# A change to a kernel

A Trainium2 kernel in raw Bass. Each change is traced through the code before it is run; then its result is given, and at the end why.

## The inputs

From the reference program:

~~~python
kernel_name = 'mk_dlrm_tower_d1_rec_r8_8f63c8'
~~~

The reference program's inputs, by name, type and shape:

~~~text
r_dense_features: float32 [2048, 128]
ids: int32 [2048, 26]
tbl_0: float32 [1250, 128]
tbl_1: float32 [1000, 128]
tbl_2: float32 [1250, 128]
tbl_3: float32 [12500, 128]
tbl_4: float32 [1250, 128]
tbl_5: float32 [1000, 128]
tbl_6: float32 [125000, 128]
tbl_7: float32 [1000, 128]
tbl_8: float32 [1250, 128]
tbl_9: float32 [1000, 128]
tbl_10: float32 [12500, 128]
tbl_11: float32 [1250, 128]
tbl_12: float32 [1250, 128]
tbl_13: float32 [1250, 128]
tbl_14: float32 [1250, 128]
tbl_15: float32 [1250, 128]
tbl_16: float32 [1250, 128]
tbl_17: float32 [1000, 128]
tbl_18: float32 [1250, 128]
tbl_19: float32 [1250, 128]
tbl_20: float32 [1000, 128]
tbl_21: float32 [1250, 128]
tbl_22: float32 [1000, 128]
tbl_23: float32 [12500, 128]
tbl_24: float32 [1000, 128]
tbl_25: float32 [1000, 128]
W_top1: float32 [607, 512]
b_top1: float32 [512]
W_top2: float32 [512, 256]
b_top2: float32 [256]
W_top3: float32 [256, 1]
~~~

## The kernel

This version passes the check below.

~~~python
from contextlib import ExitStack
import numpy as np
import concourse.bass as bass
from concourse import mybir
F32, F32R, I32 = mybir.dt.float32, mybir.dt.float32r, mybir.dt.int32
ALU = mybir.AluOpType
RELU = mybir.ActivationFunctionType.Relu
P = 128
BATCH, D, FEATURES = 2048, 128, 26
TILES = BATCH // P
PER_BLOCK = 4
BLOCKS = TILES // PER_BLOCK
LAST = BLOCKS - 1
COLS = PER_BLOCK * P
PER_HALF = 2
HALF_COLS = PER_HALF * P
VECTORS = FEATURES + 1
REACH = (VECTORS - 1) // 2
PAIRS = VECTORS * REACH
H1, H2 = 512, 256
LAYER1, LAYER2 = H1 // P, H2 // P
LOOKED_UP = {0: 1250, 1: 1000, 5: 1000, 7: 1000, 9: 1000, 17: 1000, 20: 1000, 22: 1000, 24: 1000, 25: 1000}
LOOK_FEATURES = list(LOOKED_UP)
ROW_FEATURES = [f for f in range(FEATURES) if f not in LOOKED_UP]
N_ROW, N_LOOK = len(ROW_FEATURES), len(LOOK_FEATURES)
LOOKS = BLOCKS * N_LOOK
SLOT_VECTORS = [0] + [f + 1 for f in ROW_FEATURES] + [f + 1 for f in LOOK_FEATURES]
LOOK_SLOT = 1 + N_ROW
ROWS_K = 125
ROWS_SPRAY = ROWS_K - ROWS_K % 16
CHUNKS = [LOOKED_UP[f] // ROWS_K for f in LOOK_FEATURES]
TABLE_PLACES = 4
HOT_PLACES = 20
ID_PLACES = 3
LOOK_PLACES = 15
SPLIT_AHEAD = 2
HIGH, LOW = range(2)
IN_GROUP = 4
N_GROUPS = N_ROW // IN_GROUP
IN_QUAD = 4
QUADS = P // IN_QUAD
SPAN = P // IN_QUAD
PER_BANK = 16
FILLS = QUADS // PER_BANK
WRAPPED = VECTORS + REACH
F_PER_K = P // REACH
K_PAIRS = F_PER_K * REACH
K_TILES = 1 + PAIRS // K_PAIRS
PAIR_SLICES = K_TILES - 1
STORES = 2
PAIR_LOADS = PAIR_SLICES * IN_QUAD
WEIGHT_LOADS = 7
SHORT_BANKS, LOOK_BANKS, OUT_BANKS = N_GROUPS, 2, 2
UNITS = [(m, 0, COLS) for m in range(LAST)] + [(LAST, 0, HALF_COLS), (LAST, HALF_COLS, HALF_COLS + P),
                                               (LAST, HALF_COLS + P, COLS)]
STORED = [(t, PER_HALF) for t in range(0, TILES - PER_HALF, PER_HALF)] + [(TILES - 2, 1), (TILES - 1, 1)]
OUTS = LAYER1 + LAYER2 + 1
FIRST, SECOND, THIRD = range(LAYER1), range(LAYER1, LAYER1 + LAYER2), LAYER1 + LAYER2
HALVES_AFTER = [6, 5, 5, 4]
FIRST_MOVES = [(0, 8), (8, N_LOOK)]
LOOKS_BEFORE_TURN = 4
def halves(s):
    c = CHUNKS[s % N_LOOK]
    return [range(c // 2), range(c // 2, c)]
def chunks_before(s):
    return s // N_LOOK * sum(CHUNKS) + sum(CHUNKS[:s % N_LOOK])
HALF_ENDS = [chunks_before(s) + part[-1] + 1 for s in range(LOOKS) for part in halves(s)]
def look_steps(half):
    s, h = divmod(half, 2)
    part = list(halves(s)[h])
    return [("look", s, part[:2]), ("look", s, part[2:])]
def out_steps(v):
    return ([("product", v, i, k) for i in FIRST for k in range(K_TILES)]
            + [("product", v, i, k) for i in SECOND for k in range(LAYER1)] + [("third", v)])
def matmuls(step):
    return 2 * len(step[2]) if step[0] == "look" else 2
def merge(looks, outs, spread):
    at = [(spread * (i + 0.5) / len(looks), 0, i) for i in range(len(looks))]
    at += [((i + 0.5) / len(outs), 1, i) for i in range(len(outs))]
    return [(looks, outs)[which][i] for _, which, i in sorted(at)]
def work_after(t):
    m, u = divmod(t, PER_BLOCK)
    if m == LAST:
        half = out_steps(LAST)
        return [out_steps(LAST - 1)[:12], out_steps(LAST - 1)[12:-1], half[:6],
                half[6:] + out_steps(LAST + 1) + out_steps(LAST + 2)][u]
    first = (m + 1) * 2 * N_LOOK + sum(HALVES_AFTER[:u])
    looks = [step for half in range(first, first + HALVES_AFTER[u]) for step in look_steps(half)]
    outs = out_steps(m - 1)[6 * u:6 * u + 6] if m > 0 else []
    return merge(looks, outs, 0.8 if u == PER_BLOCK - 1 else 1.0)
def steps_after(t):
    ahead = [("turn", t + 1, g) for g in range(N_GROUPS) if t + 1 < TILES]
    m, u = divmod(t, PER_BLOCK)
    if m > 1 and u == 0:
        ahead = out_steps(m - 2)[-1:] + ahead
    if t == TILES - 2:
        ahead = ahead + out_steps(LAST - 1)[-1:]
    return ahead + work_after(t)
STEPS = [steps_after(t) for t in range(TILES)]
START = [step for half in range(2 * N_LOOK) for step in look_steps(half)]
START[4 * LOOKS_BEFORE_TURN:4 * LOOKS_BEFORE_TURN] = [("turn", 0, g) for g in range(N_GROUPS)]
def done_in(steps):
    ends = []
    for step in steps:
        if step[0] == "turn":
            ends.append(step)
        elif step[0] == "look" and step[2][-1] == CHUNKS[step[1] % N_LOOK] - 1:
            ends.append(("look", step[1]))
        elif step[0] == "third":
            ends.append(("out", step[1], THIRD))
        elif step[0] == "product" and step[3] == (K_TILES if step[2] in FIRST else LAYER1) - 1:
            ends.append(("out", step[1], step[2]))
    return ends
ENDS = [done_in(steps) for steps in STEPS]
def looks_in(t):
    return [end[1] for end in ENDS[t] if end[0] == "look"]
def moves_by(t):
    return sum(len(move_parts(tile)) for tile in range(t + 1))
def move_parts(t):
    m, u = divmod(t, PER_BLOCK)
    wrap = -m * N_LOOK % LOOK_PLACES
    parts = FIRST_MOVES if u == 0 else [(0, N_LOOK)]
    cut = []
    for a, b in parts:
        cut += [(a, wrap), (wrap, b)] if a < wrap < b else [(a, b)]
    return cut
def out_number(v, i):
    return v * OUTS + i
def part_of(t):
    h = next(h for h, (first, tiles) in enumerate(STORED) if first <= t < first + tiles)
    return h, t - STORED[h][0]
def unit_parts(v):
    return [h for h, (first, _) in enumerate(STORED) if unit_of(first)[0] == v]
def unit_of(t):
    m, u = divmod(t, PER_BLOCK)
    v = next(v for v, (of, a, b) in enumerate(UNITS) if of == m and a <= u * P < b)
    return v, u - UNITS[v][1] // P
def unit_tiles(v):
    return (UNITS[v][2] - UNITS[v][1]) // P
def pair_rows():
    at = {}
    for a in range(VECTORS):
        for b in range(a + 1, VECTORS):
            at[a, b] = D + len(at)
    rows = []
    for f in range(VECTORS):
        for k in range(1, REACH + 1):
            pair = SLOT_VECTORS[f], SLOT_VECTORS[(f + k) % VECTORS]
            rows.append(at[min(pair), max(pair)])
    return rows
def build(nc, dense, ids, ids_by_feature, tables, W1, b1, W2, b2, W3, y):
    with ExitStack() as ctx:
        def sb(name, shape, dt=F32):
            return ctx.enter_context(nc.sbuf_tensor(name, shape, dt))
        def sem(name):
            return ctx.enter_context(nc.semaphore(name))
        def bank(name):
            return ctx.enter_context(nc.psum_tensor(name, [P, 512], F32))
        all_ids = sb("all_ids", [P, TILES, N_ROW], I32)
        spread_ids = sb("spread_ids", [P, ID_PLACES, COLS], I32)
        rows = sb("rows", [P, 2, N_ROW, D])
        whole_table, low_table, high_table = [], [], []
        for i in range(TABLE_PLACES):
            shape = [P, max(CHUNKS[s % N_LOOK] for s in range(i, LOOKS, TABLE_PLACES)), D]
            with nc.sbuf_tensor(f"whole_table{i}", shape, F32) as whole:
                pass
            whole_table.append(whole)
            low_table.append(sb(f"low_table{i}", shape, F32R))
            high_table.append(sb(f"high_table{i}", shape, F32R))
        table_parts = [high_table, low_table]
        one_hot = sb("one_hot", [P, HOT_PLACES, COLS], F32R)
        chunk_row = {c: sb(f"chunk_row{c}", [P, c]) for c in sorted(set(CHUNKS))}
        identity = sb("identity", [P, P])
        looked_up = sb("looked_up", [P, LOOK_PLACES, COLS])
        all_combined = sb("all_combined", [P, P * VECTORS + SPAN - VECTORS])
        combined = all_combined[:, 0:P * VECTORS].rearrange("d (p v) -> d p v", v=VECTORS)
        all_dots = sb("all_dots", [P, 2, VECTORS * PER_HALF * QUADS])
        dense_cols = sb("dense_cols", [P, 2, COLS])
        pairs = sb("pairs", [P, PAIR_SLICES, COLS])
        with nc.sbuf_tensor("w1_again", [P, H1], F32) as w1_again:
            pass
        hidden1 = sb("hidden1", [P, LAYER1, COLS])
        hidden2 = sb("hidden2", [P, LAYER2, PER_BLOCK, P])
        w1 = sb("w1", [P, K_TILES, H1])
        w2 = sb("w2", [P, LAYER1, H2])
        w3 = sb("w3", [P, LAYER2])
        bias1 = sb("bias1", [P, LAYER1])
        bias2 = sb("bias2", [P, LAYER2])
        y_sb = sb("y_sb", [P, TILES])
        block_scratch = [nc.dram_tensor(f"block_scratch{i}", (P, WRAPPED, PER_HALF * QUADS), F32).ap() for i in range(2)]
        last_scratch = [nc.dram_tensor(f"last_scratch{i}", (P, WRAPPED, STORED[2 * LAST + i][1] * QUADS), F32).ap()
                        for i in range(len(STORED) - 2 * LAST)]
        short_bank = [bank(f"short_bank{i}") for i in range(SHORT_BANKS)]
        look_bank = [bank(f"look_bank{i}") for i in range(LOOK_BANKS)]
        out_bank = [bank(f"out_bank{i}") for i in range(OUT_BANKS)]
        ids_loaded = sem("ids_loaded")
        spread_loaded = [sem(f"spread_loaded{i}") for i in range(ID_PLACES)]
        table_loaded = [sem(f"table_loaded{i}") for i in range(TABLE_PLACES)]
        table_high = sem("table_high")
        table_split = sem("table_split")
        weights_loaded = sem("weights_loaded")
        weights_folded = sem("weights_folded")
        identity_cleared = sem("identity_cleared")
        constants_ready = sem("constants_ready")
        gathered = [[sem(f"gathered{i}_{g}") for g in range(N_GROUPS)] for i in range(2)]
        dense_loaded = [sem(f"dense_loaded{i}") for i in range(2)]
        one_hot_ready = sem("one_hot_ready")
        half_done = sem("half_done")
        look_copied = sem("look_copied")
        look_moved = sem("look_moved")
        turned_done = sem("turned_done")
        even_copied = sem("even_copied")
        odd_copied = sem("odd_copied")
        dense_copied = sem("dense_copied")
        dots_done = sem("dots_done")
        dots_copied = sem("dots_copied")
        out_done = sem("out_done")
        out_copied = sem("out_copied")
        late_copied = sem("late_copied")
        scratch_stored = [sem(f"scratch_stored{i}") for i in range(5)]
        pairs_loaded = [sem(f"pairs_loaded{i}") for i in range(4)]
        y_stored = sem("y_stored")
        block = ctx.enter_context(nc.Block())
        ids_by_tile = ids.rearrange("(p t) f -> p t f", t=TILES)
        def fill_bank(b):
            return short_bank[N_GROUPS - FILLS + b]
        def group_views(t, g):
            slot = 1 + g * IN_GROUP
            return (combined[:, :, slot:slot + IN_GROUP],
                    short_bank[g][:].rearrange("d (s p) -> d p s", s=IN_GROUP))
        def landed(t, g):
            return gathered[t % 2][g], (t // 2 + 1) * 16 * IN_GROUP
        def part_stored(h):
            if h < 2 * LAST:
                return scratch_stored[h % 2], STORES * 16 * (h // 2 + 1)
            return scratch_stored[2 + h - 2 * LAST], STORES * 16
        def loaded(v):
            return pairs_loaded[max(0, v - LAST + 1)], PAIR_LOADS * len(unit_parts(v)) * 16 * (v + 1 if v < LAST else 1)
        def copied(n):
            return (out_copied, n + 1) if n < LAST * OUTS else (late_copied, n + 1 - LAST * OUTS)
        def dots_of(h):
            first, tiles = STORED[h]
            at = first % PER_HALF * VECTORS * QUADS
            return all_dots[:, first // PER_HALF % 2, at:at + VECTORS * tiles * QUADS].rearrange(
                "p (c q) -> p c q", c=VECTORS)
        def scratch_of(h):
            return block_scratch[h % 2] if h < 2 * LAST else last_scratch[h - 2 * LAST]
        def store_dots(h):
            to, of = scratch_of(h), dots_of(h)
            return [(to[:, 1:VECTORS, :], of[:, 1:VECTORS, :]), (to[:, VECTORS:WRAPPED, :], of[:, 0:REACH, :])]
        def load_pairs(v, h, k, j):
            first, tiles = STORED[h]
            u = first - UNITS[v][0] * PER_BLOCK - UNITS[v][1] // P
            to = pairs[0:K_PAIRS, k, UNITS[v][1]:UNITS[v][2]].rearrange("p (j q) -> p j q", j=IN_QUAD)
            step = WRAPPED + 1
            at = step * F_PER_K * k + 1
            of = scratch_of(h)[j * SPAN:(j + 1) * SPAN].rearrange("f g q -> (f g) q")[at:at + step * F_PER_K]
            of = of.rearrange("(f k) q -> f k q", k=step)[:, 0:REACH]
            return to[:, j, u * QUADS:(u + tiles) * QUADS], of
        def bias_and_place(v, i):
            m, a, b = UNITS[v]
            of = out_bank[out_number(v, i) % OUT_BANKS]
            if i in FIRST:
                return bias1[:, i:i + 1], hidden1[:, i, a:b], of[:, 0:b - a]
            o = i - LAYER1
            return (bias2[:, o:o + 1],
                    hidden2[:, o, a // P:b // P, :].rearrange("h u (i j) -> h j u i", j=IN_QUAD),
                    of[:, 0:b - a].rearrange("h (j u i) -> h j u i", j=IN_QUAD, u=unit_tiles(v)))
        def result_and_place(v):
            m, a, b = UNITS[v]
            return (y_sb[:, m * PER_BLOCK + a // P:m * PER_BLOCK + b // P],
                    out_bank[out_number(v, THIRD) % OUT_BANKS][:, a // P:b // P])
        @block.sync
        def _(sp):
            def load_dense(m):
                if m > 1:
                    sp.wait_ge(out_done, out_number(m - 2, LAYER1))
                    sp.wait_ge(dense_copied, (m - 1) * PER_BLOCK)
                sp.dma_start(dense_cols[:, m % 2, :], dense[:, m * COLS:(m + 1) * COLS]).then_inc(dense_loaded[m % 2], 16)
            def load_ids(s):
                m, n = divmod(s, N_LOOK)
                i = s % ID_PLACES
                sp.dma_start(spread_ids[:, i, :], ids_by_feature[m:m + 1, n, :].to_broadcast([P, COLS])).then_inc(
                    spread_loaded[i], 16)
            def load_table(s):
                n, i = s % N_LOOK, s % TABLE_PLACES
                t = tables[LOOK_FEATURES[n]].rearrange("(p c) d -> p c d", c=CHUNKS[n])
                for a, b in ((0, ROWS_SPRAY), (ROWS_SPRAY, ROWS_K)):
                    sp.dma_start(whole_table[i][a:b, 0:CHUNKS[n], :], t[a:b]).then_inc(table_loaded[i], 16)
            def load_ahead(s):
                if s + ID_PLACES < LOOKS:
                    sp.wait_ge(one_hot_ready, 2 * (s + 1))
                    load_ids(s + ID_PLACES)
                if s + TABLE_PLACES < LOOKS:
                    sp.wait_ge(half_done, 2 * (s + 1))
                    load_table(s + TABLE_PLACES)
            def load_weights():
                sp.dma_start(w1[:, 0, :], W1[0:D, :]).then_inc(weights_loaded, 16)
                sp.dma_start(w1_again[:], W1[D + PAIRS:D + PAIRS + D, :]).then_inc(weights_loaded, 16)
                sp.dma_start(w1[0:K_PAIRS, 1:K_TILES, :],
                             W1[D:D + PAIRS, :].rearrange("(k p) n -> p k n", p=K_PAIRS)).then_inc(weights_loaded, 16)
                sp.dma_start(w2[:], W2.rearrange("(k p) n -> p k n", p=P)).then_inc(weights_loaded, 16)
                with nc.allow_non_contiguous_dma(reason="a few hundred words of biases, once"):
                    sp.dma_start(w3[:], W3.rearrange("(k p) o -> p (k o)", p=P)).then_inc(weights_loaded, 16)
                    sp.dma_start(bias1[:], b1.rearrange("(k p) -> p k", p=P)).then_inc(weights_loaded, 16)
                    sp.dma_start(bias2[:], b2.rearrange("(k p) -> p k", p=P)).then_inc(weights_loaded, 16)
            def store_part(h, stores):
                sp.wait_ge(dots_copied, sum(STORED[h]) * FILLS)
                if h > 1 and h % 2 == 0 and h < 2 * LAST:
                    sp.wait_ge(*loaded(h // 2 - 1))
                for to, of in store_dots(h)[0:stores]:
                    sp.dma_start(to, of).then_inc(part_stored(h)[0], 16)
            def load_part(h, samples):
                v = unit_of(STORED[h][0])[0]
                sp.wait_ge(*part_stored(h))
                if v > 0:
                    sp.wait_ge(out_done, out_number(UNITS[v][0] - 1, LAYER1))
                for j in samples:
                    for k in range(PAIR_SLICES):
                        to, of = load_pairs(v, h, k, j)
                        sp.dma_start(to, of).then_inc(loaded(v)[0], 16)
            sp.dma_start(all_ids[:], ids_by_tile).then_inc(ids_loaded, 16)
            for s in range(ID_PLACES):
                load_ids(s)
                load_table(s)
            for s in range(ID_PLACES, TABLE_PLACES):
                load_table(s)
            load_dense(0)
            load_dense(1)
            for s in range(N_LOOK):
                load_ahead(s)
            load_weights()
            for t in range(TILES):
                m, u = divmod(t, PER_BLOCK)
                looks = looks_in(t)
                last = t == TILES - 1
                ends = [h for h, part in enumerate(STORED) if t + 1 == sum(part)]
                for h in ends:
                    if h % 2 == 1 and h < 2 * LAST:
                        load_part(h - 1, range(IN_QUAD))
                    store_part(h, 1 if last else STORES)
                for s in looks[:1]:
                    load_ahead(s)
                for h in ends:
                    if h % 2 == 1 or h >= 2 * LAST:
                        load_part(h, range(IN_QUAD // 2) if last else range(IN_QUAD))
                for s in looks[1:]:
                    load_ahead(s)
                if u == PER_BLOCK - 2 and m > 0 and m + 1 < BLOCKS:
                    load_dense(m + 1)
            sp.wait_ge(*copied(LAST * OUTS - 1))
            sp.wait_ge(*copied(len(UNITS) * OUTS - 1))
            sp.dma_start(y.rearrange("(p t) o -> p (t o)", t=TILES), y_sb[:]).then_inc(y_stored, 16)
            sp.wait_ge(y_stored, 16)
        @block.gpsimd
        def _(pool):
            def gather(t):
                for slot in range(N_ROW):
                    nc.gpsimd.indirect_dma_start(
                        rows[:, t % 2, slot, :], None, tables[ROW_FEATURES[slot]][:, :],
                        bass.IndirectOffsetOnAxis(ap=all_ids[:, t, slot:slot + 1], axis=0)).then_inc(
                            gathered[t % 2][slot // IN_GROUP], 16)
            nc.gpsimd.memset(identity[:], 0.0).then_inc(identity_cleared, 1)
            nc.gpsimd.memset(all_combined[:, P * VECTORS:], 0.0).then_inc(constants_ready, 1)
            for c in chunk_row:
                nc.gpsimd.iota(chunk_row[c][:], pattern=[[1, c]], base=0, channel_multiplier=c,
                               allow_small_or_imprecise_dtypes=True).then_inc(constants_ready, 1)
            pool.wait_ge(identity_cleared, 1)
            nc.gpsimd.affine_select(out=identity[:], in_=identity[:], compare_op=ALU.not_equal, fill=1.0, base=0,
                                    pattern=[[-1, P]], channel_multiplier=1).then_inc(constants_ready, 1)
            pool.wait_ge(ids_loaded, 16)
            gather(0)
            gather(1)
            for t in range(TILES - 2):
                pool.wait_ge(turned_done, (t + 1) * N_GROUPS)
                gather(t + 2)
        @block.tensor
        def _(pe):
            def look_up(s, chunks):
                c_all = CHUNKS[s % N_LOOK]
                if chunks[0] == 0:
                    if s >= LOOK_BANKS:
                        pe.wait_ge(look_copied, s - LOOK_BANKS + 1)
                    pe.wait_ge(table_split, s + 1)
                h = int(chunks[0] >= c_all // 2)
                pe.wait_ge(one_hot_ready, 2 * s + h + 1)
                for c in chunks:
                    for part in (HIGH, LOW):
                        last = nc.tensor.matmul(look_bank[s % LOOK_BANKS][:], table_parts[part][s % TABLE_PLACES][0:ROWS_K, c, :],
                                                one_hot[0:ROWS_K, (chunks_before(s) + c) % HOT_PLACES, :],
                                                start=(c == 0 and part == HIGH), stop=(c == c_all - 1 and part == LOW))
                if chunks[-1] in (c_all // 2 - 1, c_all - 1):
                    last.then_inc(half_done, 1)
            def out_use(v, i):
                return out_bank[out_number(v, i) % OUT_BANKS]
            def wait_for_bank(v, i):
                if out_number(v, i) >= OUT_BANKS:
                    pe.wait_ge(*copied(out_number(v, i) - OUT_BANKS))
            def product(v, i, k):
                m, a, b = UNITS[v]
                if k == 0:
                    wait_for_bank(v, i)
                if i in FIRST:
                    if i == 0 and k == 0:
                        pe.wait_ge(weights_folded, 1)
                        pe.wait_ge(dense_loaded[m % 2], (m // 2 + 1) * 16)
                    if i == 0 and k == 1:
                        pe.wait_ge(*loaded(v))
                    rows_k, last_k = (P if k == 0 else K_PAIRS), K_TILES - 1
                    weight = w1[0:rows_k, k, i * P:(i + 1) * P]
                    of = dense_cols[:, m % 2, a:b] if k == 0 else pairs[0:K_PAIRS, k - 1, a:b]
                else:
                    o, last_k = i - LAYER1, LAYER1 - 1
                    pe.wait_ge(*copied(out_number(v, k)))
                    weight, of = w2[:, k, o * P:(o + 1) * P], hidden1[:, k, a:b]
                last = nc.tensor.matmul(out_use(v, i)[:, 0:b - a], weight, of, start=(k == 0), stop=(k == last_k))
                if k == last_k:
                    last.then_inc(out_done, 1)
            def third(v):
                m, a, b = UNITS[v]
                wait_for_bank(v, THIRD)
                pe.wait_ge(*copied(out_number(v, THIRD) - 1))
                for u in range(a // P, b // P):
                    for k in range(LAYER2):
                        last = nc.tensor.matmul(out_use(v, THIRD)[:, u:u + 1], hidden2[:, k, u, :], w3[:, k:k + 1],
                                                start=(k == 0), stop=(k == LAYER2 - 1))
                last.then_inc(out_done, 1)
            def turn_group(t, g):
                if t > 0 and g >= N_GROUPS - FILLS:
                    pe.wait_ge(dots_copied, t * FILLS - N_GROUPS + g + 1)
                if t == 0 and g == 0:
                    pe.wait_ge(constants_ready, 2 + len(chunk_row))
                pe.wait_ge(*landed(t, g))
                for q in range(IN_GROUP):
                    last = nc.tensor.transpose(short_bank[g][:, q * P:(q + 1) * P], rows[:, t % 2, g * IN_GROUP + q, :],
                                               identity[:])
                last.then_inc(turned_done, 1)
            def dot_tile(t):
                pe.wait_ge(even_copied, (t + 1) * N_GROUPS // 2)
                pe.wait_ge(odd_copied, (t + 1) * N_GROUPS // 2)
                pe.wait_ge(dense_copied, t + 1)
                pe.wait_ge(look_moved, moves_by(t))
                for b in range(FILLS):
                    for q in range(PER_BANK):
                        for j in range(IN_QUAD):
                            at = ((b * PER_BANK + q) * IN_QUAD + j) * VECTORS
                            last = nc.tensor.matmul(fill_bank(b)[j * SPAN:(j + 1) * SPAN, q * VECTORS:(q + 1) * VECTORS],
                                                    all_combined[:, at:at + SPAN], all_combined[:, at:at + VECTORS],
                                                    start=True, stop=True)
                    last.then_inc(dots_done, 1)
            def work(steps):
                for kind, *of in steps:
                    if kind == "look":
                        look_up(*of)
                    elif kind == "product":
                        product(*of)
                    elif kind == "third":
                        third(*of)
                    else:
                        turn_group(*of)
            work(START)
            for t in range(TILES):
                dot_tile(t)
                work(STEPS[t])
        @block.scalar
        def _(act):
            def high_part(s):
                if s >= LOOKS:
                    return
                i, c = s % TABLE_PLACES, CHUNKS[s % N_LOOK]
                if s >= TABLE_PLACES:
                    act.wait_ge(half_done, 2 * (s - TABLE_PLACES + 1))
                act.wait_ge(table_loaded[i], (s // TABLE_PLACES + 1) * 32)
                nc.scalar.copy(high_table[i][0:ROWS_K, 0:c, :], whole_table[i][0:ROWS_K, 0:c, :]).then_inc(table_high, 1)
            def copy_look(s):
                if s >= LOOK_PLACES:
                    act.wait_ge(look_moved, moves_by((s - LOOK_PLACES) // N_LOOK * PER_BLOCK + PER_BLOCK - 1))
                act.wait_ge(half_done, 2 * (s + 1))
                nc.scalar.copy(looked_up[:, s % LOOK_PLACES, :], look_bank[s % LOOK_BANKS][:]).then_inc(look_copied, 1)
            def wait_for_tile(t):
                if t > 0:
                    act.wait_ge(dots_done, t * FILLS)
            def move_looks(t, of_part):
                m, u = divmod(t, PER_BLOCK)
                for a, b in move_parts(t):
                    if u == 0 and not of_part[0] <= a < of_part[1]:
                        continue
                    s = m * N_LOOK + a
                    act.wait_ge(look_copied, m * N_LOOK + b)
                    wait_for_tile(t)
                    place = s % LOOK_PLACES
                    nc.scalar.copy(combined[:, :, LOOK_SLOT + a:LOOK_SLOT + b],
                                   looked_up[:, place:place + b - a, u * P:(u + 1) * P].rearrange("d n p -> d p n")).then_inc(
                                       look_moved, 1)
            def copy_dense(t):
                m, u = divmod(t, PER_BLOCK)
                v, place = unit_of(t)
                _, a, b = UNITS[v]
                act.wait_ge(dense_loaded[m % 2], (m // 2 + 1) * 16)
                wait_for_tile(t)
                nc.scalar.copy(
                    combined[:, :, 0].rearrange("d (i j) -> d j i", j=IN_QUAD),
                    dense_cols[:, m % 2, a:b].rearrange("d (j u i) -> d u j i", j=IN_QUAD, u=unit_tiles(v))[:, place]).then_inc(
                        dense_copied, 1)
            def copy_group(t, g):
                act.wait_ge(turned_done, t * N_GROUPS + g + 1)
                wait_for_tile(t)
                to, of = group_views(t, g)
                nc.scalar.copy(to, of).then_inc(odd_copied, 1)
            def copy_dots(t, b):
                h, place = part_of(t)
                if h > 1 and place == 0 and b == 0:
                    act.wait_ge(*part_stored(min(h - 2, 2 * LAST - 1)))
                act.wait_ge(dots_done, t * FILLS + b + 1)
                at = place * QUADS + b * PER_BANK
                nc.scalar.copy(dots_of(h)[:, :, at:at + PER_BANK],
                               fill_bank(b)[:, 0:PER_BANK * VECTORS].rearrange("p (q c) -> p c q", q=PER_BANK)).then_inc(
                                   dots_copied, 1)
            def copy_out(v, i):
                if (v, i) == (0, 0):
                    act.wait_ge(weights_loaded, WEIGHT_LOADS * 16)
                act.wait_ge(out_done, out_number(v, i) + 1)
                if i == THIRD:
                    to, of = result_and_place(v)
                    nc.scalar.copy(to, of).then_inc(out_copied, 1)
                else:
                    bias, to, of = bias_and_place(v, i)
                    nc.scalar.activation(to, of, RELU, bias=bias).then_inc(out_copied, 1)
            def copy_ends(ends):
                for kind, *of in ends:
                    if kind == "turn":
                        t, g = of
                        if g % 2 == 1:
                            copy_group(t, g)
                        if g == N_GROUPS - 1 and t > 0:
                            move_looks(t, FIRST_MOVES[0])
                    elif kind == "look":
                        s, = of
                        copy_look(s)
                        m, n = divmod(s, N_LOOK)
                        if m == 0 and n == FIRST_MOVES[0][1] - 1:
                            move_looks(0, FIRST_MOVES[0])
                        if n == N_LOOK - 1:
                            move_looks(m * PER_BLOCK, FIRST_MOVES[1])
                        high_part(s + SPLIT_AHEAD)
                    elif of[0] < LAST:
                        copy_out(*of)
            for s in range(SPLIT_AHEAD):
                high_part(s)
            start = done_in(START)
            copy_ends(start[:LOOKS_BEFORE_TURN])
            copy_dense(0)
            copy_ends(start[LOOKS_BEFORE_TURN:])
            for t in range(TILES):
                for b in range(FILLS):
                    copy_dots(t, b)
                if t + 1 < TILES:
                    copy_dense(t + 1)
                    copy_ends(ENDS[t])
            v, h = len(UNITS) - 1, len(STORED) - 1
            act.wait_ge(dots_copied, TILES * FILLS)
            to, of = store_dots(h)[1]
            nc.scalar.dma_start(to, of).then_inc(part_stored(h)[0], 16)
            act.wait_ge(*part_stored(h))
            act.wait_ge(out_done, out_number(LAST - 1, LAYER1))
            for j in range(IN_QUAD // 2, IN_QUAD):
                for k in range(PAIR_SLICES):
                    to, of = load_pairs(v, h, k, j)
                    nc.scalar.dma_start(to, of).then_inc(loaded(v)[0], 16)
        @block.vector
        def _(dve):
            def split_table(s):
                i, c = s % TABLE_PLACES, CHUNKS[s % N_LOOK]
                dve.wait_ge(table_high, s + 1)
                nc.vector.tensor_tensor(low_table[i][0:ROWS_K, 0:c, :], whole_table[i][0:ROWS_K, 0:c, :],
                                        high_table[i][0:ROWS_K, 0:c, :], ALU.subtract).then_inc(table_split, 1)
            def make_half(half):
                s, h = divmod(half, 2)
                c_all = CHUNKS[s % N_LOOK]
                if h == 0:
                    dve.wait_ge(spread_loaded[s % ID_PLACES], (s // ID_PLACES + 1) * 16)
                if HALF_ENDS[half] > HOT_PLACES:
                    last_read = HALF_ENDS[half] - 1 - HOT_PLACES
                    dve.wait_ge(half_done, 1 + next(i for i, end in enumerate(HALF_ENDS) if last_read < end))
                for c in halves(s)[h]:
                    to, of = one_hot[:, (chunks_before(s) + c) % HOT_PLACES, :], spread_ids[:, s % ID_PLACES, :]
                    row = chunk_row[c_all][:, c:c + 1]
                    if s < N_LOOK:
                        last = nc.vector.tensor_scalar(to, of, row, None, ALU.is_equal)
                    else:
                        last = nc.vector.tensor_tensor(to, of, row.to_broadcast([P, COLS]), ALU.is_equal)
                last.then_inc(one_hot_ready, 1)
                if h == 1:
                    split_table(s)
            def copy_group(t, g):
                dve.wait_ge(turned_done, t * N_GROUPS + g + 1)
                if t > 0:
                    dve.wait_ge(dots_done, t * FILLS)
                to, of = group_views(t, g)
                nc.vector.tensor_copy(to, of).then_inc(even_copied, 1)
            def copy_out(v, i):
                dve.wait_ge(out_done, out_number(v, i) + 1)
                if i == THIRD:
                    to, of = result_and_place(v)
                    nc.vector.tensor_copy(to, of).then_inc(late_copied, 1)
                else:
                    bias, to, of = bias_and_place(v, i)
                    nc.vector.tensor_scalar(to, of, bias, 0.0, ALU.add, ALU.max).then_inc(late_copied, 1)
            def make(made, count):
                for half in range(made, min(made + count, 2 * LOOKS)):
                    make_half(half)
                return min(made + count, 2 * LOOKS)
            dve.wait_ge(constants_ready, 2 + len(chunk_row))
            made = make(0, 2 * LOOKS_BEFORE_TURN + 2)
            for g in range(0, N_GROUPS, 2):
                copy_group(0, g)
            made = make(made, 2 * N_LOOK - made + 4)
            dve.wait_ge(weights_loaded, WEIGHT_LOADS * 16)
            nc.vector.tensor_tensor(w1[:, 0, :], w1[:, 0, :], w1_again[:], ALU.add).then_inc(weights_folded, 1)
            for t in range(LAST * PER_BLOCK):
                for g in range(0, N_GROUPS, 2):
                    copy_group(t + 1, g)
                made = make(made, HALVES_AFTER[t % PER_BLOCK])
            for t in range(LAST * PER_BLOCK, TILES):
                if t + 1 < TILES:
                    for g in range(0, N_GROUPS, 2):
                        copy_group(t + 1, g)
                for kind, *of in ENDS[t]:
                    if kind == "out" and of[0] >= LAST:
                        copy_out(*of)
_INS = (['r_dense_features', 'ids'] + [f'tbl_{i}' for i in range(FEATURES)]
        + ['W_top1', 'b_top1', 'W_top2', 'b_top2', 'W_top3'])
def kernel(**inputs):
    import concourse.bacc as bacc
    from concourse.bass_utils import run_bass_kernel_spmd as run
    nc = bacc.Bacc("TRN2", target_bir_lowering=False, num_devices=1)
    order = list(range(D)) + pair_rows() + list(range(D + PAIRS, D + PAIRS + D))
    arrays, args = {}, {}
    for name in _INS:
        a = np.asarray(inputs[name])
        if name == 'W_top1':
            a = a[np.array(order)]
        if name == 'ids':
            a = a[:, ROW_FEATURES]
        if name == 'r_dense_features':
            a = a.reshape(QUADS, IN_QUAD, TILES, D)
            columns = []
            for m, first, last in UNITS:
                t = a[:, :, m * PER_BLOCK + first // P:m * PER_BLOCK + last // P, :]
                columns.append(t.transpose(3, 1, 2, 0).reshape(D, last - first))
            a = np.concatenate(columns, axis=1)
        a = np.ascontiguousarray(a)
        arrays["in_" + name] = a
        args[name] = nc.dram_tensor("in_" + name, a.shape, mybir.dt.from_np(a.dtype), kind="ExternalInput").ap()
    a = np.asarray(inputs['ids'])[:, LOOK_FEATURES].reshape(P, BLOCKS, PER_BLOCK, N_LOOK)
    a = np.ascontiguousarray(a.transpose(1, 3, 2, 0).reshape(BLOCKS, N_LOOK, COLS))
    arrays["in_ids_by_feature"] = a
    by_feature = nc.dram_tensor("in_ids_by_feature", a.shape, mybir.dt.from_np(a.dtype), kind="ExternalInput").ap()
    y = nc.dram_tensor("out_y", (BATCH, 1), F32, kind="ExternalOutput").ap()
    build(nc, args['r_dense_features'], args['ids'], by_feature, [args[f'tbl_{i}'] for i in range(FEATURES)],
          args['W_top1'], args['b_top1'], args['W_top2'], args['b_top2'], args['W_top3'], y)
    return run(nc, [arrays], core_ids=[0]).results[0]["out_y"]
~~~

## The check

Each version is built for the chip and then run in the instruction-level simulator with its race detector on. The run must end, and the outputs must be finite and agree with the reference within bounds. A version can fail by a data race, a semaphore race, a deadlock, NaN or inf, wrong values, a read of memory that it has not written, or a refusal by the build. The simulator fills memory that was never written with NaN and refuses most reads of bytes that still belong to an earlier tile. The race detector takes semaphore waits and drains, with what follows from them, as order. Queue order serves between TensorE's matmuls and transposes, except in the row-tile case below; on another engine it does not order a compute instruction's write after an earlier compute instruction's read, whatever the distance. It also counts as data races, when nothing orders them, two engines on one PSUM bank and 32-partition quadrant, reads included; two matmuls from different row tiles of one tiling mode into one bank and quadrant; and two Pool instructions in which different Q7 cores both read or both write the same 16 partitions, the cores being counted from each operand's start partition. A wait on an engine's compute instruction covers its earlier compute instructions. Most reads of SBUF or PSUM bytes last written under another tensor's name are refused, padding included.

## Change 1, to the kernel above

~~~diff
--- before.py
+++ after.py
@@ -57,6 +57,8 @@
 OUTS = LAYER1 + LAYER2 + 1
 FIRST, SECOND, THIRD = range(LAYER1), range(LAYER1, LAYER1 + LAYER2), LAYER1 + LAYER2
 HALVES_AFTER = [6, 5, 5, 4]
+DOT_PIECES = 4
+STEPS_BETWEEN = 2
 FIRST_MOVES = [(0, 8), (8, N_LOOK)]
 LOOKS_BEFORE_TURN = 4
 def halves(s):
@@ -81,22 +83,31 @@
 def work_after(t):
     m, u = divmod(t, PER_BLOCK)
     if m == LAST:
-        half = out_steps(LAST)
-        return [out_steps(LAST - 1)[:12], out_steps(LAST - 1)[12:-1], half[:6],
-                half[6:] + out_steps(LAST + 1) + out_steps(LAST + 2)][u]
+        half, one, two = out_steps(LAST), out_steps(LAST + 1), out_steps(LAST + 2)
+        return [out_steps(LAST - 1)[:12], out_steps(LAST - 1)[12:], half[:6],
+                half[6:-1] + one[:2] + half[-1:] + one[2:-1] + two[:2] + one[-1:] + two[2:]][u]
     first = (m + 1) * 2 * N_LOOK + sum(HALVES_AFTER[:u])
     looks = [step for half in range(first, first + HALVES_AFTER[u]) for step in look_steps(half)]
     outs = out_steps(m - 1)[6 * u:6 * u + 6] if m > 0 else []
-    return merge(looks, outs, 0.8 if u == PER_BLOCK - 1 else 1.0)
-def steps_after(t):
-    ahead = [("turn", t + 1, g) for g in range(N_GROUPS) if t + 1 < TILES]
+    if u > 0:
+        return merge(looks, outs, 0.8 if u == PER_BLOCK - 1 else 1.0)
+    beside = (DOT_PIECES - 1) * STEPS_BETWEEN
+    return looks[:beside] + merge(looks[beside:], outs, 1.0)
+def steps_of(t):
     m, u = divmod(t, PER_BLOCK)
+    work = work_after(t)
+    between = 0 if m == LAST and u % 2 == 0 else STEPS_BETWEEN
+    steps = []
+    for piece in range(DOT_PIECES):
+        steps.append(("dots", t, piece))
+        if piece < DOT_PIECES - 1:
+            steps += work[:between]
+            work = work[between:]
     if m > 1 and u == 0:
-        ahead = out_steps(m - 2)[-1:] + ahead
-    if t == TILES - 2:
-        ahead = ahead + out_steps(LAST - 1)[-1:]
-    return ahead + work_after(t)
-STEPS = [steps_after(t) for t in range(TILES)]
+        steps += out_steps(m - 2)[-1:]
+    steps += [("turn", t + 1, g) for g in range(N_GROUPS) if t + 1 < TILES]
+    return steps + work
+STEPS = [steps_of(t) for t in range(TILES)]
 START = [step for half in range(2 * N_LOOK) for step in look_steps(half)]
 START[4 * LOOKS_BEFORE_TURN:4 * LOOKS_BEFORE_TURN] = [("turn", 0, g) for g in range(N_GROUPS)]
 def done_in(steps):
@@ -104,6 +115,10 @@
     for step in steps:
         if step[0] == "turn":
             ends.append(step)
+        elif step[0] == "dots":
+            fill, rest = divmod(step[2] + 1, DOT_PIECES // FILLS)
+            if rest == 0:
+                ends.append(("dots", step[1], fill - 1))
         elif step[0] == "look" and step[2][-1] == CHUNKS[step[1] % N_LOOK] - 1:
             ends.append(("look", step[1]))
         elif step[0] == "third":
@@ -435,18 +450,21 @@
                     last = nc.tensor.transpose(short_bank[g][:, q * P:(q + 1) * P], rows[:, t % 2, g * IN_GROUP + q, :],
                                                identity[:])
                 last.then_inc(turned_done, 1)
-            def dot_tile(t):
-                pe.wait_ge(even_copied, (t + 1) * N_GROUPS // 2)
-                pe.wait_ge(odd_copied, (t + 1) * N_GROUPS // 2)
-                pe.wait_ge(dense_copied, t + 1)
-                pe.wait_ge(look_moved, moves_by(t))
-                for b in range(FILLS):
-                    for q in range(PER_BANK):
-                        for j in range(IN_QUAD):
-                            at = ((b * PER_BANK + q) * IN_QUAD + j) * VECTORS
-                            last = nc.tensor.matmul(fill_bank(b)[j * SPAN:(j + 1) * SPAN, q * VECTORS:(q + 1) * VECTORS],
-                                                    all_combined[:, at:at + SPAN], all_combined[:, at:at + VECTORS],
-                                                    start=True, stop=True)
+            def dot_piece(t, piece):
+                if piece == 0:
+                    pe.wait_ge(even_copied, (t + 1) * N_GROUPS // 2)
+                    pe.wait_ge(odd_copied, (t + 1) * N_GROUPS // 2)
+                    pe.wait_ge(dense_copied, t + 1)
+                    pe.wait_ge(look_moved, moves_by(t))
+                quads = QUADS // DOT_PIECES
+                for quad in range(piece * quads, (piece + 1) * quads):
+                    b, q = divmod(quad, PER_BANK)
+                    for j in range(IN_QUAD):
+                        at = (quad * IN_QUAD + j) * VECTORS
+                        last = nc.tensor.matmul(fill_bank(b)[j * SPAN:(j + 1) * SPAN, q * VECTORS:(q + 1) * VECTORS],
+                                                all_combined[:, at:at + SPAN], all_combined[:, at:at + VECTORS],
+                                                start=True, stop=True)
+                if (piece + 1) * quads % PER_BANK == 0:
                     last.then_inc(dots_done, 1)
             def work(steps):
                 for kind, *of in steps:
@@ -456,11 +474,12 @@
                         product(*of)
                     elif kind == "third":
                         third(*of)
+                    elif kind == "dots":
+                        dot_piece(*of)
                     else:
                         turn_group(*of)
             work(START)
             for t in range(TILES):
-                dot_tile(t)
                 work(STEPS[t])
         @block.scalar
         def _(act):
@@ -528,7 +547,12 @@
                     nc.scalar.activation(to, of, RELU, bias=bias).then_inc(out_copied, 1)
             def copy_ends(ends):
                 for kind, *of in ends:
-                    if kind == "turn":
+                    if kind == "dots":
+                        t, b = of
+                        copy_dots(t, b)
+                        if b == FILLS - 1 and t + 1 < TILES:
+                            copy_dense(t + 1)
+                    elif kind == "turn":
                         t, g = of
                         if g % 2 == 1:
                             copy_group(t, g)
@@ -552,11 +576,7 @@
             copy_dense(0)
             copy_ends(start[LOOKS_BEFORE_TURN:])
             for t in range(TILES):
-                for b in range(FILLS):
-                    copy_dots(t, b)
-                if t + 1 < TILES:
-                    copy_dense(t + 1)
-                    copy_ends(ENDS[t])
+                copy_ends(ENDS[t])
             v, h = len(UNITS) - 1, len(STORED) - 1
             act.wait_ge(dots_copied, TILES * FILLS)
             to, of = store_dots(h)[1]
@@ -622,11 +642,10 @@
                     copy_group(t + 1, g)
                 made = make(made, HALVES_AFTER[t % PER_BLOCK])
             for t in range(LAST * PER_BLOCK, TILES):
-                if t + 1 < TILES:
-                    for g in range(0, N_GROUPS, 2):
-                        copy_group(t + 1, g)
                 for kind, *of in ENDS[t]:
-                    if kind == "out" and of[0] >= LAST:
+                    if kind == "turn" and of[1] % 2 == 0:
+                        copy_group(*of)
+                    elif kind == "out" and of[0] >= LAST:
                         copy_out(*of)
 _INS = (['r_dense_features', 'ids'] + [f'tbl_{i}' for i in range(FEATURES)]
         + ['W_top1', 'b_top1', 'W_top2', 'b_top2', 'W_top3'])
~~~

### Trace

1. The diff, hunk by hunk.
- Constants: `DOT_PIECES = 4`, `STEPS_BETWEEN = 2`.
- `work_after`: reorders the work of the last block; for u == 0 of earlier blocks it puts six look steps first.
- `steps_of`: dots pieces become steps, with work between them; the turns of tile t+1 follow the last piece.
- `done_in`: emits ("dots", t, fill) after pieces 1 and 3.
- TensorE: `dot_tile` becomes `dot_piece`; same banks (short_bank[2], [3]), same `dots_done` count.
- ScalarE: `copy_dots` and `copy_dense` are driven by ENDS.
- VectorE, last block: turns and outs are taken in ENDS order.

2. Constants. N_ROW = 16, N_GROUPS = 4, QUADS = 32, FILLS = 2, PER_BANK = 16. VECTORS = 27, REACH = 13, F_PER_K = 9, K_PAIRS = 117, K_TILES = 4. FIRST = 0..3, SECOND = 4, 5, THIRD = 6, OUTS = 7. `out_steps` has 16 + 8 + 1 = 25 steps. CHUNKS = [10, 8, 8, ...], sum 82; LOOKS = 40. In `dot_piece`, quads = 8: pieces 0 and 1 cover q 0..15 of b = 0, pieces 2 and 3 those of b = 1. The increment comes when 8(piece+1) % 16 == 0, so after pieces 1 and 3. In `done_in`, divmod(step[2]+1, 2) gives rest 0 at piece 1 (fill 0) and piece 3 (fill 1). The counts agree.

3. Does every step survive the slicing? Tiles 0..11 have between = 2, so six steps come out; work has at least 2·4 look steps. For m == LAST, u = 0 and 2 have between 0. u = 1 takes `out_steps(LAST - 1)[12:]`, 13 steps, six between pieces, seven after. u = 3 takes half[6:-1] and so on, six between. The third of unit 2 formerly preceded the turns at TILES-2 and now sits at the end of tile 13; unit 0's third is in tile 8 (m = 2, u = 0), unit 1's third in tile 12 (m = 3, u = 0). Outs of unit m-1 in tiles 4m..4m+3 take 6u:6u+6, which are 24 steps without the third. The out order remains monotone: unit 0's third in tile 8 must precede unit 1's products.

4. Tile 8 is m = 2, u = 0. `steps += out_steps(m - 2)[-1:]` appends unit 0's third after the pieces, but `work` is sliced between pieces first. Is a product of unit 1 ahead of it? `work_after` puts `looks[:6]` first when u == 0, and exactly 3·2 = 6 are consumed; halves for u == 0 are six, giving 12 look steps. So no product is moved ahead. Tile 12 has between 0, so all of `out_steps(2)[:12]` follows unit 1's third. Tile 4 is m = 1: no third. Order kept.

5. Looks between pieces: `look_up` waits `look_copied >= s-1`, `table_split >= s+1` and `one_hot_ready`. The ScalarE order now interleaves. Tile 0: first = 20, so s = 10, 11, 12, each two halves with two steps each. The six steps are: s = 10 half 0 (two), half 1 (two) and s = 11 half 0 (two). s = 10 ends between pieces 1 and 2. ENDS[0] = dots 0, look 10, dots 1, turns of tile 1, look 11, look 12. ScalarE does copy_dots(0,0), copy_look(10), high_part(12), copy_dots(0,1), copy_dense(1), groups. PE waits for look 10: `look_copied >= 9`, look 8 copied in START. `table_split >= 11` needs DVE `split_table(10)`.

6. Is DVE far enough ahead? Before tile 0 it made 2·10 + 4 = 24 halves, s = 0..11. The halves read before the tile 1 turns are 20, 21, 22; all are made. Does making halves 22, 23 need anything late? split_table(11) needs `table_high >= 12`, and high_part(11) follows copy_look(9) in START. high_part(11) waits for half_done of s = 7. Half 23 waits on a one_hot place: ends at 82+10+8 = 100, last_read 79, in s = 9. Half 22 ends at 96. Fine. `weights_loaded`: SP issues weights after load_ahead for s = 0..9, which wait half_done to 20, met in START. load_ahead(9) waits `one_hot_ready` 20. Fine.

7. Generally: before tile t's turns of t+1, DVE has made 24 + sum of the earlier HALVES_AFTER; PE has consumed 20 plus the same sum, plus three halves between pieces. Margin 4 ≥ 3. At other u the pieces take `merge(looks, outs)`, six steps in total, at most three halves plus a partial. Starts may be mid-half? Each tile begins at a half, and six look steps are exactly three halves. So at most three. Do the fourth half's table splits matter? For u with an odd start, half start = 26 for t = 1, s = 13 half 0; table_split(13) is attached to half 27. PE waits table_split >= s+1 at chunk 0 of s, so it needs half 2s+1 made. t = 1: consumed 26, made 30, three halves 26, 27, 28; s = 14 needs half 29; made. t = 2: start 31 (s = 15 half 1), made 35: halves 31, 32, 33; s = 16 needs 33. t = 3: start 36, made 40, halves 36, 37, 38 need 39. All met. But can DVE make them before PE moves on? Those halves' waits: table_high for s is high_part(s), run after copy_look(s-2).

8. Test t = 1: split_table(14) needs high_part(14), after copy_look(12). ENDS[0] ends with look 12, before ENDS[1]. t = 3: halves 36..38 are s = 18, 19; high_part(19) follows copy_look(17), in tile 2's work. t = 2: s = 16 requires copy_look(14): does it end in tile 1 after or before? Halves 26..30 are s = 13, 14 and 15 half 0, so 14 is copied there. Tile 0: s = 11 needs copy_look(9). One-hot: half 33's last_read goes back 20 chunks, over 2 vectors earlier; chunks consumed by then. For t = 1 half 29, the end for s = 14 is 82 + 42 - 2 ... chunk sum 10+8·4 = 42, end 124, last_read 103, in s = 12 (100..107). s = 12 half 1 is 104..107, so half 24 suffices, in tile 0. Met. spread_loaded and table_loaded depend on SP.

9. SP, tile loop, is in `looks_in(t)` order: store_part waits dots_copied of the tile, then load_ahead. Now looks in pieces occur before dots_copied of t. At t = 1 (end of part 0): store_part(0) waits dots_copied 4, which needs PE pieces of tile 1 to finish, including looks 13 and 14 half 0. Those need ids and tables whose loads SP issues earlier. Table s = 14 is loaded by load_ahead(10), ids s = 14 by load_ahead(11); looks_in(0) = 10, 11, 12, all before t = 1. Good. t = 3: looks 18 (halves 36, 37) and 19 half 0: ids 19 by load_ahead(16), table 19 by load_ahead(15). looks_in(2): halves 31..35, s = 15, 16, 17. Good. At t = 3, SP first does load_part(0), waiting part_stored(0) and nothing of out_done as v = 0. Part 2 (t = 5) waits loaded(0), a DMA count. For v > 0, load_part waits out_done of unit v-1's LAYER1, that is four FIRST products. Unit 0's fourth finishes within out steps 0..15, tiles 4..6; load_part(2) is at t = 7. Good. Unit 2's first layer is in tiles 12 and 13 (steps 0..15); load_part(6) for v = 3 is at t = 13: tiles 12, 13 formula. STORED 6 = (12, 2) ends at t = 13, `h >= 2*LAST`, waits out_done 2·7+4 = 18. Steps 12..15 of unit 2 are in tile 13, the first four between pieces. Of SP, PE waits in unit 2's first layer only for dense_loaded[0], issued at t = 6, and loaded(2), issued at t = 11. Good.

10. ScalarE against PE in tiles 4..11: products between pieces wait `copied(n-2)` where ScalarE has copy_out in ENDS order, the same order as PE. ScalarE at ("dots", t, 0) waits only dots_done, which PE has reached in order. copy_dots at place 0 waits part_stored(h-2), issued at h's tile end and before. At t = 4, part_stored(0) was issued at t = 1. ENDS keep ScalarE and PE in one order, so no circular wait.

11. move_looks changes: copy_ends at look n == 9 runs move_looks(m·4, (8,10)) with wait_for_tile: block 1's last look, s = 19, ends in tile 3. Could it come between pieces? Halves 36..39 at t = 3; s = 19's half 1 is steps 6, 7 of looks. Six steps with outs merged at m > 0 are fewer; at m = 0, looks 36..38 are in pieces, half 39 afterwards. So its move waits dots_done 4·2 = 8, after pieces of tile 3. PE does not wait on it until tile 4. The first-part move at turn g == 3 needs looks 0..7, s = 10..17, copied in tiles 0 to 2: `act.wait_ge(look_copied, 18)`. Met. looked_up place: copy_look(s >= 15) waits moves of the block of s-15. s = 15..19 in tiles 1..3 wait moves_by(3) (s-15 = 0..4, block 0), hence the block 0 tile 3 move, which occurs at the turn of tile 3 in tile 2's steps.

12. That wait must be checked: s = 15 ends in tile 2 (halves 30, 31), before or after turn 3? Half 31 is the first half of tile 2, now between pieces 0 and 1, its steps 0 and 1. So ENDS[2] begins with dots? Steps: piece 0, look(15) ×2, piece 1. done_in yields ("look", 15) first, then dots fill 0, then dots fill 1, then turns of tile 3, where `move_looks(3, ...)` runs. copy_look(15) waits `look_moved >= moves_by((15-15)//10*4+3)` = moves_by(3). The moves of tile 3 are issued by ScalarE itself, later in the same queue. Before, the turns preceded the looks in `steps_after`, so the move of tile 3 came first. This is a self-wait.

13. Recount. moves_by(3): tile 0 has wrap 0, parts (0,8), (8,10): two; tiles 1..3 one each; total 5. Moves done by ScalarE before tile 2's ENDS: tile 0 two, tile 1 in ENDS[0], tile 2 in ENDS[1]: 4. The fifth, move_looks(3), sits in ENDS[2] at turn g == 3. Was half 31 really s = 15's last? first = 20 + 6 + 5 = 31, divmod(31, 2) = (15, 1), halves c//2..c-1 with c = CHUNKS[5] = 8: parts [4,5], [6,7]; the second ends at 7 = c-1, so ("look", 15) is emitted. Its position for m = 0: outs = [], so merge returns the looks in order and `work[:2]` are these two steps. `s >= LOOK_PLACES`, 15 >= 15, holds. ScalarE therefore waits look_moved >= 5 with 4 ever attained.

14. Does any other engine raise `look_moved`? Only `move_looks` on ScalarE. The queue is in-order, so ScalarE never reaches it. PE proceeds to the turns of tile 3 and stops at `dots_copied` and later waits; DVE and SP follow.

15. The rest: PSUM use in pieces is unchanged in bank and tile form; look and out banks are other tensors. The DVE loop in the last block follows ENDS, which keeps turns and outs in PE order. No race is met before tile 2.

16. Forecast: ScalarE stalls for ever in tile 2 at copy_look(15), on every schedule; a deadlock.

Verdict before the run: it deadlocks (chance of passing: 3 in 100).

### Result

The version deadlocked.

~~~text
DeadlockException: Deadlock detected!
simulate(): machine quiescent with 5 timeline(s) still parked — deadlock:
  Core 0: ACT waits for an instruction of its own.
  Core 0: ACT is stuck at I-4973 (EventSemaphore, just before kernel.py:498): look_moved (Sem127) is 4 and must be >= 5. ACT I-4999 (TensorCopy, kernel.py:511) would add 1, but comes 17 instructions after this wait, on the same engine; 19 more instructions would add to it.
  Core 0: PL is stuck at I-667 (RegisterMove, just before kernel.py:374): turned_done (Sem128) is 14 and must be >= 16. PE I-2062 (Matmult, kernel.py:450) would add 1, but comes 4 instructions after I-2058, where PE is stuck; 49 more instructions would add to it.
  Core 0: PE is stuck at I-2058 (EventSemaphore, just before kernel.py:450): dots_copied (Sem133) is 4 and must be >= 5. ACT I-4979 (TensorCopy, kernel.py:535) would add 1, but comes 4 instructions after I-4973, where ACT is stuck; 27 more instructions would add to it.
  Core 0: DVE is stuck at I-5661 (EventSemaphore, just before kernel.py:620): turned_done (Sem128) is 14 and must be >= 15. PE I-2062 (Matmult, kernel.py:450) would add 1, but comes 4 instructions after I-2058, where PE is stuck; 49 more instructions would add to it.
  Core 0: SP is stuck at I-162 (DMACopy, kernel.py:298): one_hot_ready (Sem124) is 35 and must be >= 36. DVE I-5667 (TensorTensor, kernel.py:611) would add 1, but comes 5 instructions after I-5661, where DVE is stuck; 44 more instructions would add to it.
~~~

## Trying a fix

Steps 12 and 13 found it: ACT's copy_look(15) needs look_moved (Sem127) 5 and finds 4, because I-4999, the tile 3 move, comes 17 instructions later on ACT. Tiles 6 and 10 repeat it with looks 25 and 35. Only ScalarE's order needs mending.

~~~diff
--- before.py
+++ after.py
@@ -127,5 +127,12 @@
             ends.append(("out", step[1], step[2]))
     return ends
-ENDS = [done_in(steps) for steps in STEPS]
+def ends_of(t):
+    ends = done_in(STEPS[t])
+    if t % PER_BLOCK != PER_BLOCK - 2:
+        return ends
+    stop = max(i for i, end in enumerate(ends) if end[0] == "turn") + 1
+    early = [end for end in ends[:stop] if end[0] == "look"]
+    return [end for end in ends[:stop] if end[0] != "look"] + early + ends[stop:]
+ENDS = [ends_of(t) for t in range(TILES)]
 def looks_in(t):
     return [end[1] for end in ENDS[t] if end[0] == "look"]
~~~

In tiles 2, 6 and 10 ScalarE now issues the block's last move before copying looks 15, 25 and 35. TensorE keeps its interleaving: looks 15 and 16 fit the two look banks, and look 17, which needs copy 15, follows the turns. The later high_part(17) and high_part(18) serve splits that DVE makes after its turn copies. The remaining risk is a later stall or race, since nothing beyond tile 2 has run. Chance of passing: 86 in 100.

The patched version passed the check.

The run confirms that the slot waits can be met and that no second fault lay behind them; it was in the simulator, not on a chip. The patch cures the fault. TensorE keeps its interleaving; given up is the place beside the pieces of four copies, looks 15, 16, 25 and 35, which could not run there anyway, and of `high_part` 17, 18, 27 and 37, which ScalarE issues after them. Setting `between` to 0 in `steps_of` for those tiles might also serve (not run), but would drop part of the change.

## Why change 1 failed

A wait in an in-order queue must not need an increment that the same queue issues later. `copy_look` waits for a slot's release, and the release is ScalarE's own move. Before the change `return ahead + work_after(t)` put the turns, and with them that move, ahead of every look of the tile.

A chip would hang too: the page "Debugging Trainium Hangs" of the Trainium skill lists unsatisfiable semaphore waits as a cause of kernel hangs.

The trace in hindsight. The forecast of the trace was right; steps 12 and 13 decided it with the count of 5 against 4.

Step 3 is false in "formerly preceded the turns at TILES-2": `ahead = ahead + out_steps(LAST - 1)[-1:]` put that third after the turns.

Step 7 is wrong to give 26 as an odd start: 26 is even, and the odd start is tile 2's 31.

Step 9 is false in "out_done of unit v-1's LAYER1" for units 4 and 5: `out_number(UNITS[v][0] - 1, LAYER1)` names unit 2 for both.

Step 10 is false in "issued at h's tile end": part h-2 is stored at the end of its own last tile. It is also false in "so no circular wait": a shared order does not exclude ScalarE waiting for its own later move, as step 12 shows.

Step 11 is false in "s = 15..19 in tiles 1..3 wait": look 15 ends in tile 2, so these copies fall in tiles 2 and 3. Its "Met" for `look_copied` 18 fails as well, since copy 15 never runs.

Step 12's list of `ENDS[2]` leaves out look 16: it ends between pieces 2 and 3, so it comes between dots fill 0 and dots fill 1.

The pass of the patched version settles the doubts about DVE lead and SP loads in the simulator.

To carry over. When steps are reordered across engines that follow one shared list, check each wait on a slot's release against an increment that the same engine issues: count how many slots are taken before that increment now comes.
